# A change to a kernel

A Trainium2 kernel in Tile for eight cores. Each change is traced through the code before it is run; then its result is given, and at the end why.

## The inputs

From the reference program:

~~~python
kernel_name = 'mk_macaron_d1_jaxref_r8_71a774'
~~~

The reference program's inputs, by name, type and shape, before any split over the cores:

~~~text
L0_attn_x: bfloat16 [2, 2048, 256]
L0_attn_conv_w: bfloat16 [3, 256, 192]
L0_attn_conv_b: bfloat16 [192]
L0_attn_wq: bfloat16 [64, 8, 64]
L0_attn_bq: bfloat16 [8, 64]
L0_attn_wk: bfloat16 [64, 8, 64]
L0_attn_bk: bfloat16 [8, 64]
L0_attn_wv: bfloat16 [64, 8, 64]
L0_attn_bv: bfloat16 [8, 64]
L0_attn_wo: bfloat16 [8, 64, 64]
L0_attn_bo: bfloat16 [64]
L0_attn_proj_w: bfloat16 [64, 256]
L0_attn_proj_b: bfloat16 [256]
L0_ffn_gate_up_proj: bfloat16 [8, 352, 256]
L0_ffn_down_proj: bfloat16 [8, 256, 176]
L0_ffn_router_w: bfloat16 [8, 256]
~~~

## The kernel

This version passes the check below.

~~~python
import numpy as np
import concourse.bass as bass
import concourse.tile as tile
from concourse import mybir
BF = mybir.dt.bfloat16
FH = mybir.dt.float16
F32 = mybir.dt.float32
ACTF = mybir.ActivationFunctionType
ALU = mybir.AluOpType
AX = mybir.AxisListType
GROUPS = [list(range(8))]
def input_shard_spec():
    every = ("core_a", "core_b", "hbm")
    return {"L0_attn_x": ("core_a", ("core_b", "hbm"), None),
            "L0_ffn_gate_up_proj": (every, None, None),
            "L0_ffn_down_proj": (every, None, None)}
def kernel(tc, ins, outs):
    nc = tc.nc
    V, S, G, T, DS = nc.vector, nc.scalar, nc.gpsimd, nc.tensor, nc.sync
    ins = {k: v[tuple(slice(None) for _ in v.shape)] for k, v in ins.items()}
    x = ins["L0_attn_x"]
    out = outs[0][:, :, :]
    with tc.sbuf_pool(name="const", bufs=1) as cp, \
            tc.sbuf_pool(name="work", bufs=2) as wp, \
            tc.psum_pool(name="ps", bufs=1) as pp:
        label = [""]
        def ps(shape, dt, *_):
            n = int(np.prod(shape[1:]))
            t = pp.tile([128, 512 if dt == F32 else 1024], dt, tag="r", bufs=8, name="ps" + label[0])
            v = t[0:shape[0], 0:n]
            if len(shape) == 3:
                v = v.rearrange("p (a b) -> p a b", a=shape[1])
            elif len(shape) == 4:
                v = v.rearrange("p (a b c) -> p a b c", a=shape[1], b=shape[2])
            return v
        wz = cp.tile([128, 512], BF, name="wz")
        V.memset(wz[:], 0.0)
        def ident(dt, name):
            t = cp.tile([128, 128], dt, name=name)
            G.memset(t[:], 0.0)
            G.affine_select(out=t[:], in_=t[:], compare_op=ALU.not_equal, fill=1.0, base=0,
                            pattern=[[-1, 128]], channel_multiplier=1)
            return t
        idb = ident(BF, "idb")
        idh = ident(FH, "idh")
        tb = cp.tile([128, 1], F32, name="tb")
        V.memset(tb[:], 0.0)
        S.activation(out=tb[:], in_=tb[:], func=ACTF.Silu)
        mh = cp.tile([128, 2], F32, name="mh")
        V.memset(mh[:], -0.5)
        gsrc = ins["L0_ffn_gate_up_proj"][0, :, :].rearrange("(g h) d -> h g d", g=2)
        HC = [(0, 128), (128, 176)]
        gn = []
        for h0, h1 in HC:
            t = cp.tile([h1 - h0, 2, 256], BF, name="gn%d" % h0)
            DS.dma_start(out=t[:], in_=gsrc[h0:h1, :, :])
            gn.append(t)
        xv = x.rearrange("a (t p) d -> p (a t) d", p=128)
        xs = [None] * 4
        for half in (1, 0):
            t = cp.tile([128, 2, 256], BF, name="xs%d" % half)
            S.dma_start(out=t[:], in_=xv[:, half * 2:half * 2 + 2, :])
            xs[half * 2], xs[half * 2 + 1] = t[:, 0, :], t[:, 1, :]
        dnn = cp.tile([128, 2, 176], BF, name="dnn")
        DS.dma_start(out=dnn[:], in_=ins["L0_ffn_down_proj"][0, :, :].rearrange("(t p) h -> p t h", p=128))
        rwn = cp.tile([8, 256], BF, name="rwn")
        S.dma_start(out=rwn[:], in_=ins["L0_ffn_router_w"])
        wqkv = cp.tile([64, 3, 512], BF, name="wqkv")
        won = cp.tile([128, 4, 64], BF, name="won")
        pw = cp.tile([64, 256], BF, name="pw")
        for i, n in enumerate(("wq", "wk", "wv")):
            (DS, S)[i % 2].dma_start(out=wqkv[:, i, :], in_=ins["L0_attn_" + n].rearrange("d h k -> d (h k)"))
        S.dma_start(out=won[:], in_=ins["L0_attn_wo"].rearrange("h k o -> (h k) o").rearrange("(c p) o -> p c o", p=128))
        S.dma_start(out=pw[:], in_=ins["L0_attn_proj_w"])
        bqv = cp.tile([128, 2, 4], BF, name="bqv")
        cb = cp.tile([128, 2], BF, name="cb")
        bo = cp.tile([64, 1], BF, name="bo")
        pbn = cp.tile([1, 256], BF, name="pbn")
        with nc.allow_non_contiguous_dma(reason="small bias columns"):
            DS.dma_start(out=bqv[:, 0, :], in_=ins["L0_attn_bq"].rearrange("h k -> (h k)").rearrange("(c p) -> p c", p=128))
            DS.dma_start(out=bqv[:, 1, :], in_=ins["L0_attn_bv"].rearrange("h k -> (h k)").rearrange("(c p) -> p c", p=128))
            DS.dma_start(out=bo[:], in_=ins["L0_attn_bo"].unsqueeze(1))
            DS.dma_start(out=pbn[:], in_=ins["L0_attn_proj_b"].unsqueeze(0))
            cbs = ins["L0_attn_conv_b"]
            DS.dma_start(out=cb[0:64, 0:1], in_=cbs[64:128].unsqueeze(1))
            DS.dma_start(out=cb[64:128, 0:1], in_=cbs[64:128].unsqueeze(1))
            DS.dma_start(out=cb[0:64, 1:2], in_=cbs[0:64].unsqueeze(1))
            DS.dma_start(out=cb[64:128, 1:2], in_=cbs[128:192].unsqueeze(1))
        cw = cp.tile([128, 3, 2, 192], BF, name="cw")
        for t in range(3):
            DS.dma_start(out=cw[:, t, :, :],
                         in_=ins["L0_attn_conv_w"][t, :, :].rearrange("(k p) c -> p k c", p=128))
        pid = DS.partition_id()
        selt = np.zeros((8, 8), np.float32)
        for r in range(8):
            if r % 4:
                selt[r, r - 1] = 1.0
        seld = nc.inline_tensor(selt, name="halo_sel")
        hsel = cp.tile([128, 8], F32, name="hsel")
        DS.dma_start(out=hsel[:], in_=seld[bass.ds(pid, 1), :].partition_broadcast(128))
        def ln_stats(src, tag):
            n = len(src)
            st = wp.tile([128, n, 6], F32, tag="st" + tag, name="st", bufs=4)
            mv = wp.tile([128, n, 2], F32, tag="mv" + tag, name="mv", bufs=4)
            for t in range(n):
                V.bn_stats(out=st[:, t, :], in_=src[t])
                V.bn_aggr(out=mv[:, t, :], in_=st[:, t, :])
            rs = wp.tile([128, n], F32, tag="rs" + tag, name="rs", bufs=4)
            ve = wp.tile([128, n], F32, tag="ve" + tag, name="ve", bufs=4)
            G.tensor_scalar(out=ve[:], in0=mv[:, :, 1], scalar1=1e-5, scalar2=None, op0=ALU.add)
            G.tensor_tensor(out=rs[:], in0=ve[:], in1=mh[:, 0:n], op=ALU.pow)
            return mv, rs
        def norm(src, mv, rs, t, tag):
            h = wp.tile([128, 256], FH, tag="h" + tag, name="h", bufs=4)
            V.tensor_scalar(out=h[:], in0=src, scalar1=mv[:, t, 0:1], scalar2=rs[:, t:t + 1],
                            op0=ALU.subtract, op1=ALU.mult)
            return h
        def transpose_h(h):
            pt = ps([128, 2, 128], FH, "t", 2)
            for k in range(2):
                T.transpose(pt[:, k, :], h[:, k * 128:(k + 1) * 128], idh[:])
            return pt
        h1T = [cp.tile([128, 2, 128], FH, name="h1T%d" % i) for i in range(4)]
        xT = cp.tile([128, 2, 512], BF, name="xT")
        lnx = [None, None]
        def ln_x(half):
            lnx[half] = ln_stats([xs[half * 2], xs[half * 2 + 1]], "a%d" % half)
            yield
            h = [norm(xs[half * 2 + c], lnx[half][0], lnx[half][1], c, "a") for c in (1, 0)]
            yield
            for c in (1, 0):
                pt = transpose_h(h[1 - c])
                S.copy(out=h1T[half * 2 + c][:], in_=pt[:])
                yield
        selT = cp.tile([8, 8, 16], FH, name="selT")
        G.memset(selT[:], 0.0)
        G.affine_select(out=selT[:], in_=selT[:], compare_op=ALU.not_equal, fill=1.0, base=0,
                        pattern=[[-1, 8], [0, 16]], channel_multiplier=1)
        onesb = cp.tile([128, 128], BF, name="onesb")
        V.memset(onesb[:], 1.0)
        JG = [(0, 4), (4, 8), (8, 11)]
        ws = [cp.tile([128, (j1 - j0) * 64], BF, name="ws%d" % j0) for j0, j1 in JG]
        wT = [cp.tile([128, 8, (j1 - j0) * 64], BF, name="wT%d" % j0) for j0, j1 in JG]
        dsd = [cp.tile([h1 - h0, 256], BF, name="dsd%d" % h0) for h0, h1 in HC]
        dT = [cp.tile([128, (h1 - h0) // 16, 256], BF, name="dT%d" % h0) for h0, h1 in HC]
        def own_transpose():
            pts = []
            for i, (h0, h1) in enumerate(HC):
                pt = ps([128, 4, h1 - h0], BF)
                for k in range(2):
                    for g in range(2):
                        T.transpose(pt[:, k * 2 + g, :], gn[i][:, g, k * 128:(k + 1) * 128], idb[0:h1 - h0, 0:h1 - h0])
                pts.append(pt)
            for i, (j0, j1) in enumerate(JG):
                o = (j0 % 8) * 16
                (S.copy if i == 1 else V.tensor_copy)(
                    out=ws[i][:].rearrange("p (q c j) -> p c j q", q=16, c=4),
                    in_=pts[j0 // 8][:, :, o:o + (j1 - j0) * 16].rearrange("p c (j q) -> p c j q", q=16))
                inc = cc.remote_dma_broadcast_einops(wT[i][:], ws[i][:], remote_sem=cc.sems[5 + i], repeat="R p f -> S p R f")
                cc.wait_inc(cc.sems[5 + i], inc, acquire=[wT[i][:]])
            yield
            inc = 0
            for i, (h0, h1) in enumerate(HC):
                pt = ps([h1 - h0, 256], BF)
                for t in range(2):
                    T.transpose(pt[:, t * 128:(t + 1) * 128], dnn[:, t, h0:h1], idb[:])
                V.tensor_copy(out=dsd[i][:], in_=pt[:])
                inc += cc.remote_dma_broadcast_einops(dT[i][:].rearrange_multi_partition("(r q) j d -> r q j d", q=16), dsd[i][:],
                                                      remote_sem=cc.sems[8], repeat="R (j q) d -> S R q j d", sizes={"q": 16})
            cc.wait_inc(cc.sems[8], inc, acquire=[t[:] for t in dT])
            yield
        def w_tile(j, g, k):
            i = j // 4
            j0, j1 = JG[i]
            w = wT[i][:].rearrange("p e (i c) -> p (e i) c", i=16)
            return w[:, :, (k * 2 + g) * (j1 - j0) + j - j0]
        def router(lg, n, tag, res):
            m8 = wp.tile([128, n, 8], F32, tag="m8" + tag, name="m8", bufs=3)
            for t in range(n):
                V.max(out=m8[:, t, :], in_=lg[:, t, :])
            df = wp.tile([128, n], F32, tag="df" + tag, name="df", bufs=3)
            G.tensor_tensor(out=df[:], in0=m8[:, :, 0], in1=m8[:, :, 1], op=ALU.subtract)
            th = wp.tile([128, n], F32, tag="th" + tag, name="th", bufs=3)
            S.activation(out=th[:], in_=df[:], func=ACTF.Tanh, scale=0.5)
            hi = wp.tile([128, n], F32, tag="hi" + tag, name="hi", bufs=3)
            G.tensor_scalar(out=hi[:], in0=th[:], scalar1=0.5, scalar2=None, op0=ALU.mult)
            lo = wp.tile([128, n], F32, tag="lo" + tag, name="lo", bufs=3)
            G.tensor_scalar(out=lo[:], in0=th[:], scalar1=-0.25, scalar2=0.25, op0=ALU.mult, op1=ALU.add)
            g1 = wp.tile([128, n, 8], F32, tag="g1" + tag, name="g1", bufs=3)
            g2 = wp.tile([128, n, 8], F32, tag="g2" + tag, name="g2", bufs=3)
            cwt = wp.tile([128, n, 8], FH, tag="cwt" + tag, name="cwt", bufs=3)
            for t in range(n):
                G.tensor_scalar(out=g1[:, t, :], in0=lg[:, t, :], scalar1=m8[:, t, 0:1], scalar2=hi[:, t:t + 1],
                                op0=ALU.is_ge, op1=ALU.mult)
                G.tensor_scalar(out=g2[:, t, :], in0=lg[:, t, :], scalar1=m8[:, t, 1:2], scalar2=lo[:, t:t + 1],
                                op0=ALU.is_ge, op1=ALU.mult)
            G.tensor_tensor(out=cwt[:], in0=g1[:], in1=g2[:], op=ALU.add)
            yield
            pt = ps([8, n, 128], FH, "t", 2)
            for t in range(n):
                T.transpose(pt[:, t, :], cwt[:, t, :], idh[:])
            cT = wp.tile([8, n * 128], FH, tag="cT" + tag, name="cT", bufs=3)
            S.copy(out=cT[:], in_=pt[:].rearrange("e t p -> e (t p)"))
            yield
            px = ps([128, n * 128], F32, "t", 2)
            T.matmul(px[:], lhsT=selT[:].rearrange("e a b -> e (a b)"), rhs=cT[:], start=True, stop=True)
            cwx = wp.tile([128, n * 128], FH, tag="cwx" + tag, name="cwx", bufs=4)
            S.copy(out=cwx[:], in_=px[:])
            res.append(cwx)
        def gate_up(hT, act, silus, cwx, pool_groups):
            late = []
            def scale(gi, n, t, a):
                (G if gi in pool_groups else V).tensor_tensor(
                    out=a[:, 0:n, :], in0=t[:, 0:n, :], in1=cwx().unsqueeze(1).broadcast_to([128, n, 128]), op=ALU.mult)
            for gi, (j0, j1) in enumerate(JG):
                n = j1 - j0
                pg = ps([128, n, 128], F32)
                pu = ps([128, n, 128], F32)
                for pt, g in ((pg, 0), (pu, 1)):
                    for j in range(j0, j1):
                        for k in range(2):
                            T.matmul(pt[:, j - j0, :], lhsT=w_tile(j, g, k), rhs=hT[:, k, :],
                                     start=(k == 0), stop=(k == 1))
                sg = wp.tile([128, 4, 128], FH, tag="sg", name="sg", bufs=4)
                silus.append(S.activation(out=sg[:, 0:n, :], in_=pg[:], func=ACTF.Silu))
                t = wp.tile([128, 4, 128], FH, tag="su%d" % gi, name="su", bufs=4)
                V.tensor_tensor(out=t[:, 0:n, :], in0=sg[:, 0:n, :], in1=pu[:], op=ALU.mult)
                a = wp.tile([128, 4, 128], FH, tag="act%d" % gi, name="act", bufs=4)
                act.append(a)
                if cwx() is None:
                    late.append((gi, n, t, a))
                else:
                    scale(gi, n, t, a)
                yield
            for l in late:
                scale(*l)
            yield
        def down(act):
            pd = ps([128, 256], F32)
            for j in range(11):
                T.matmul(pd[:], lhsT=act[j // 4][:, j % 4, :], rhs=dT[j // 8][:, j % 8, :],
                         start=(j == 0), stop=(j == 10))
            return pd
        rwT = cp.tile([128, 2, 8], BF, name="rwT")
        def first_router():
            pt = ps([128, 2, 8], BF, "t", 2)
            for k in range(2):
                T.transpose(pt[:, k, :], rwn[:, k * 128:(k + 1) * 128], idb[0:8, 0:8])
            V.tensor_copy(out=rwT[:], in_=pt[:])
            for k in range(2):
                pt = ps([128, 512], BF, "t", 2)
                for t in range(4):
                    T.transpose(pt[:, t * 128:(t + 1) * 128], xs[t][:, k * 128:(k + 1) * 128], idb[:])
                S.copy(out=xT[:, k, :], in_=pt[:])
            yield
            pl = ps([128, 5, 8], F32, "t", 2)
            for k in range(2):
                T.matmul(pl[:, 4, :], lhsT=onesb[:], rhs=rwT[:, k, :], start=(k == 0), stop=(k == 1))
            for t in range(4):
                for k in range(2):
                    T.matmul(pl[:, t, :], lhsT=xT[:, k, t * 128:(t + 1) * 128], rhs=rwT[:, k, :],
                             start=(k == 0), stop=(k == 1))
            csw = cp.tile([128, 8], F32, name="csw")
            V.tensor_copy(out=csw[:], in_=pl[:, 4, :])
            lg = wp.tile([128, 4, 8], F32, name="lg")
            for hh in range(2):
                sl = slice(hh * 2, hh * 2 + 2)
                mv, rs = lnx[hh]
                V.tensor_tensor(out=lg[:, sl, :], in0=mv[:, :, 0:1].broadcast_to([128, 2, 8]),
                                in1=csw[:].unsqueeze(1).broadcast_to([128, 2, 8]), op=ALU.mult)
                V.tensor_tensor(out=lg[:, sl, :], in0=pl[:, sl, :], in1=lg[:, sl, :], op=ALU.subtract)
                V.tensor_tensor(out=lg[:, sl, :], in0=lg[:, sl, :], in1=rs[:].unsqueeze(2).broadcast_to([128, 2, 8]), op=ALU.mult)
            yield
            yield from router(lg, 4, "a", cwx1)
            yield
        wqT = cp.tile([128, 4, 128], BF, name="wqT")
        wkT = cp.tile([128, 4, 2, 64], BF, name="wkT")
        wvT = cp.tile([128, 4, 2, 64], BF, name="wvT")
        am = cp.tile([128, 4, 128], FH, name="am")
        ub = cp.tile([128, 4], F32, name="ub")
        wop = cp.tile([128, 4, 256], FH, name="wop")
        bm = cp.tile([128, 4, 256], FH, name="bm")
        cst = cp.tile([128, 256], F32, name="cst")
        cbf = cp.tile([128, 2], F32, name="cbf")
        cwa = cp.tile([128, 3, 2, 2, 2, 64], BF, name="cwa")
        kbd = [cp.tile([128, 2, 128], FH, name="kbd%d" % b) for b in range(4)]
        vb = [cp.tile([128, 65], FH, name="vb%d" % b) for b in range(4)]
        mq = cp.tile([128, 128], BF, name="mq")
        def attn_consts():
            for t in [wqT, wkT, wvT] + kbd:
                V.memset(t[:], 0.0)
            for b in range(4):
                V.memset(vb[b][:, 64:65], 1.0)
            G.memset(mq[:], 0.0)
            G.affine_select(out=mq[:], in_=mq[:], compare_op=ALU.is_ge, fill=-1e9, base=0,
                            pattern=[[-1, 128]], channel_multiplier=1)
        def filler():
            while True:
                pwm = ps([128, 512], F32)
                T.matmul(pwm[:], lhsT=wz[:, 0:128], rhs=wz[:], start=True, stop=True)
                yield
        def conv_consts():
            G.tensor_copy(out=cbf[:], in_=cb[:])
            G.tensor_copy(out=cwa[:, :, :, 0, 0, :], in_=cw[:, :, :, 64:128])
            G.tensor_copy(out=cwa[:, :, :, 0, 1, :], in_=cw[:, :, :, 64:128])
            G.tensor_copy(out=cwa[:, :, :, 1, 0, :], in_=cw[:, :, :, 0:64])
            G.tensor_copy(out=cwa[:, :, :, 1, 1, :], in_=cw[:, :, :, 128:192])
            yield
        def attn_fold():
            for i, dst in ((0, wqT), (1, wkT), (2, wvT)):
                pt = ps([128, 4, 64], BF, "t", 2)
                for c in range(4):
                    T.transpose(pt[:, c, :], wqkv[:, i, c * 128:(c + 1) * 128], idb[0:64, 0:64])
                if i == 0:
                    V.tensor_copy(out=dst[:, :, 0:64], in_=pt[:])
                else:
                    V.tensor_copy(out=dst[0:64, :, 0, :], in_=pt[0:64, :, :])
                    V.tensor_copy(out=dst[64:128, :, 1, :], in_=pt[64:128, :, :])
                yield
            pt = ps([64, 4, 128], BF, "t", 2)
            for c in range(4):
                T.transpose(pt[:, c, :], won[:, c, :], idb[:])
            woT = cp.tile([64, 4, 128], BF, name="woT")
            S.copy(out=woT[:], in_=pt[:])
            yield
            pa = ps([128, 4, 128], F32, "t", 2)
            for c in range(4):
                T.matmul(pa[:, c, :], lhsT=wqT[:, c, :], rhs=wkT[:, c, :, :].rearrange("p a b -> p (a b)"),
                         start=True, stop=True)
            S.activation(out=am[:], in_=pa[:], func=ACTF.Copy, scale=0.125)
            yield
            for hh in range(2):
                pt = ps([128, 2, 256], F32, "t", 2)
                for c in range(2):
                    T.matmul(pt[:, c, :], lhsT=woT[:, hh * 2 + c, :], rhs=pw[:], start=True, stop=True)
                S.copy(out=wop[:, hh * 2:hh * 2 + 2, :], in_=pt[:])
            yield
            for hh in range(2):
                pt = ps([128, 2, 256], F32, "t", 2)
                for c in range(2):
                    T.matmul(pt[:, c, :], lhsT=wvT[:, hh * 2 + c, :, :].rearrange("p a b -> p (a b)"),
                             rhs=wop[:, hh * 2 + c, :], start=True, stop=True)
                S.copy(out=bm[:, hh * 2:hh * 2 + 2, :], in_=pt[:])
            yield
            pu_ = ps([128, 4], F32, "t", 2)
            for c in range(4):
                T.matmul(pu_[:, c:c + 1], lhsT=wkT[:, c, :, :].rearrange("p a b -> p (a b)"), rhs=bqv[:, 0, c:c + 1],
                         start=True, stop=True)
            V.tensor_scalar(out=ub[:], in0=pu_[:], scalar1=0.125, scalar2=None, op0=ALU.mult)
            yield
            pc = ps([128, 256], F32, "t", 2)
            for c in range(4):
                T.matmul(pc[:], lhsT=bqv[:, 1, c:c + 1].broadcast_to([128, 128]), rhs=wop[:, c, :],
                         start=(c == 0), stop=False)
            T.matmul(pc[:], lhsT=bo[:].broadcast_to([64, 128]), rhs=pw[:], start=False, stop=False)
            T.matmul(pc[:], lhsT=onesb[0:1, :], rhs=pbn[:], start=False, stop=True)
            S.copy(out=cst[:], in_=pc[:])
            yield
        x1 = [cp.tile([128, 256], F32, name="x1_%d" % b) for b in range(4)]
        xr = [cp.tile([128, 256], F32, name="xr_%d" % b) for b in range(4)]
        x2 = [cp.tile([128, 256], F32, name="x2_%d" % b) for b in range(4)]
        h2T = [cp.tile([128, 2, 130], FH, name="h2T%d" % b) for b in range(4)]
        h3T = [cp.tile([128, 2, 128], FH, name="h3T%d" % b) for b in range(4)]
        ob = [cp.tile([128, 256], BF, name="ob%d" % b) for b in range(4)]
        hall = cp.tile([128, 8, 4], FH, name="hall")
        hm = cp.tile([128, 4], FH, name="hm")
        oall = [cp.tile([128, 8, 256], BF, name="oall%d" % b) for b in range(4)]
        sil1, sil2, cwx1 = [], [], []
        def ffn1(b, after_down=None):
            act = []
            yield from gate_up(h1T[b], act, sil1, lambda: cwx1[0][:, b * 128:(b + 1) * 128] if cwx1 else None, (1,))
            pd = down(act)
            V.tensor_tensor(out=x1[b][:], in0=pd[:], in1=xs[b], op=ALU.add)
            G.tensor_tensor(out=xr[b][:], in0=x1[b][:], in1=cst[:], op=ALU.add)
            mv, rs = ln_stats([x1[b][:]], "b")
            yield
            h = norm(x1[b][:], mv, rs, 0, "b")
            yield
            pt = transpose_h(h)
            S.copy(out=h2T[b][:, :, 2:130], in_=pt[:])
            if b == 3:
                V.tensor_copy(out=hm[:].rearrange("p (k t) -> p k t", k=2), in_=pt[:, :, 126:128])
            else:
                V.tensor_copy(out=h2T[b + 1][:, :, 0:2], in_=pt[:, :, 126:128])
            yield
        exps = []
        def attention(b):
            pk = ps([128, 2, 128], F32, "t", 2)
            for m in (1, 0):
                i = 0
                for t in range(3):
                    for k in range(2):
                        T.matmul(pk[:, m, :], lhsT=cwa[:, t, k, m, :, :].rearrange("p a b -> p (a b)"),
                                 rhs=h2T[b][:, k, t:t + 128], start=(i == 0), stop=(i == 5))
                        i += 1
            qv = wp.tile([128, 128], FH, tag="qv", name="qv", bufs=4)
            S.activation(out=qv[:], in_=pk[:, 1, :], func=ACTF.Identity, bias=cbf[:, 1:2])
            for par in range(2):
                sl = slice(par * 64, par * 64 + 64)
                S.activation(out=kbd[b][sl, par, :], in_=pk[sl, 0, :], func=ACTF.Identity, bias=cbf[sl, 0:1])
            yield
            pq = ps([128, 4, 128], F32, "t", 2)
            for c in range(4):
                T.matmul(pq[:, c, :], lhsT=am[:, c, :], rhs=qv[:], start=True, stop=True)
            qt = wp.tile([128, 4, 128], FH, tag="qt", name="qt", bufs=4)
            V.tensor_tensor(out=qt[:, 0:2, :], in0=pq[:, 0:2, :], in1=ub[:, 0:2].unsqueeze(2).broadcast_to([128, 2, 128]), op=ALU.add)
            for c in (2, 3):
                S.activation(out=qt[:, c, :], in_=pq[:, c, :], func=ACTF.Identity, bias=ub[:, c:c + 1])
            pv = ps([128, 128], FH, "t", 2)
            T.transpose(pv[:], qv[:], idh[:])
            S.copy(out=vb[b][:, 0:64], in_=pv[:, 64:128])
            yield
            mn = wp.tile([128, 8], BF, tag="mn", name="mn", bufs=4)
            mm = wp.tile([128, 8, 128], BF, tag="mm", name="mm", bufs=4)
            for hh in range(2):
                sl = slice(hh * 4, hh * 4 + 4)
                mqb = mq[:].unsqueeze(1).broadcast_to([128, 4, 128])
                p1 = ps([128, 4, 128], F32)
                T.matmul(p1[:], lhsT=idb[:], rhs=mqb, start=True, stop=False)
                for c in range(2):
                    T.matmul(p1[:, c * 2:c * 2 + 2, :].rearrange("p a s -> p (a s)"), lhsT=qt[:, hh * 2 + c, :],
                             rhs=kbd[b][:].rearrange("p a s -> p (a s)"), start=False, stop=(c == 1))
                V.tensor_reduce(out=mn[:, sl], in_=p1[:], axis=AX.X, op=ALU.max, negate=True)
                (V if hh else G).tensor_tensor(out=mm[:, sl, :], in0=mqb, in1=mn[:, sl].unsqueeze(2).broadcast_to([128, 4, 128]), op=ALU.add)
            yield
            prs = []
            for par in range(2):
                p2 = ps([128, 4, 128], F32)
                T.matmul(p2[:], lhsT=kbd[b][:, par, :], rhs=qt[:].rearrange("p c q -> p (c q)"), start=True, stop=False)
                for c in range(4):
                    T.matmul(p2[:, c, :], lhsT=mm[:, c * 2 + par, :], rhs=idb[:], start=False, stop=(c == 3))
                pr = wp.tile([128, 4, 128], BF, tag="P%d" % par, name="P", bufs=4)
                exps.append(S.activation(out=pr[:], in_=p2[:], func=ACTF.Exp))
                prs.append(pr)
            yield
            cx = wp.tile([128, 4, 2, 64], FH, tag="cx", name="cx", bufs=4)
            for par in range(2):
                pcx = ps([128, 4, 65], F32)
                for c in range(4):
                    T.matmul(pcx[:, c, :], lhsT=prs[par][:, c, :], rhs=vb[b][:], start=True, stop=True)
                rd = wp.tile([128, 4], F32, tag="rd", name="rd", bufs=4)
                V.reciprocal(out=rd[:], in_=pcx[:, :, 64])
                V.tensor_tensor(out=cx[:, :, par, :], in0=pcx[:, :, 0:64], in1=rd[:].unsqueeze(2).broadcast_to([128, 4, 64]), op=ALU.mult)
            yield
            pt = ps([128, 4, 128], FH, "t", 2)
            for c in range(4):
                T.transpose(pt[:, c, :], cx[:, c, :, :].rearrange("p a d -> p (a d)"), idh[:])
            cxT = wp.tile([128, 4, 128], FH, tag="cxT", name="cxT", bufs=4)
            S.copy(out=cxT[:], in_=pt[:])
            yield
            po = ps([128, 256], F32, "d", 2)
            for c in range(4):
                T.matmul(po[:], lhsT=cxT[:, c, :], rhs=bm[:, c, :], start=(c == 0), stop=(c == 3))
            V.tensor_tensor(out=x2[b][:], in0=po[:], in1=xr[b][:], op=ALU.add)
            mv, rs = ln_stats([x2[b][:]], "c")
            yield
            h = norm(x2[b][:], mv, rs, 0, "c")
            yield
            pt = transpose_h(h)
            S.copy(out=h3T[b][:], in_=pt[:])
            yield
        cwx2 = [[] for _ in range(4)]
        def router2(b):
            pl2 = ps([128, 1, 8], F32)
            for k in range(2):
                T.matmul(pl2[:, 0, :], lhsT=h3T[b][:, k, :], rhs=rwT[:, k, :], start=(k == 0), stop=(k == 1))
            lg2 = wp.tile([128, 1, 8], F32, tag="lg2", name="lg2", bufs=4)
            S.copy(out=lg2[:], in_=pl2[:])
            yield from router(lg2, 1, "b", cwx2[b])
            yield
        def ffn2(b):
            act = []
            yield from gate_up(h3T[b], act, sil2, lambda: cwx2[b][0][:] if cwx2[b] else None, (1,) if b else ())
            pd = down(act)
            V.tensor_tensor(out=ob[b][:], in0=pd[:], in1=x2[b][:], op=ALU.add)
            for i, (p0, p1) in enumerate([(0, 128)] if b else [(0, 64), (64, 128)]):
                sem = cc.sems[9 if i else b]
                inc = cc.remote_dma_broadcast_einops(oall[b][p0:p1, :, :], ob[b][p0:p1, :], remote_sem=sem, repeat="R p f -> S p R f")
                cc.wait_inc(sem, inc, acquire=[oall[b][p0:p1, :, :]])
                (S if i else DS).dma_start(out=of[p0:p1, b, :, :], in_=oall[b][p0:p1, :, :])
            yield
        def nosync(after, before, why):
            tc.add_manual_dep(after.ins, before.ins.name,
                              mybir.DependencyInfo(mybir.DependencyClass.NoSync, mybir.DependencyReason.DATA), reason=why)
        of = out.rearrange("a t d -> (a t) d").rearrange("(r b p) d -> p b r d", r=8, p=128)
        def halo_send():
            inc = cc.remote_dma_broadcast_einops(hall[:], hm[:], remote_sem=cc.sems[4], repeat="R p f -> S p R f")
            cc.wait_inc(cc.sems[4], inc, acquire=[hall[:]])
            yield
        def halo_recv():
            hw_ = cp.tile([128, 8, 4], F32, name="hw_")
            V.tensor_tensor(out=hw_[:], in0=hall[:], in1=hsel[:].unsqueeze(2).broadcast_to([128, 8, 4]), op=ALU.mult)
            with nc.allow_low_precision(reason="one nonzero term"):
                V.tensor_reduce(out=h2T[0][:, :, 0:2], in_=hw_[:].rearrange("p r (k t) -> p k t r", k=2), axis=AX.X, op=ALU.add)
            yield
        plan = """
            z z z z z z z l1 l0 o r l1 l1 l1 o r w w w w r l0 w z l0 l0
            f3 w f2 w r f3 f2 r f3 w f2 f3 w f2 c f1 f3 f1 f2 f1 f1 f3 f0 f3 hs f2 f0 f1 f2 f0 f0 a3
            f1 f0 f1 a3 a2 f0 a3 a2 z f0 hr a1 a0 a2
            a1 a0 a3 a1 a2 a3 a0 a3 a1 a3 a2 a0 a2 a1 a3 a2 a1 a0 a3 a2 q3 a1 a0 g3 a2 q2 a0 a1 g3 a1 a0 q1 g3 a0
            q3 q0 g2 q3 q2 g3 g2 q2 g3 g2 q1 g2 g1 q1 q0 g2 g1 q0 g1 g1 g0 g1 g0 g0 g0 g0
        """.split()
        with tc.collective(replica_groups=GROUPS, sems=10,
                           shared_outs=[t[:] for t in [hall] + dT + oall + wT]) as cc:
            attn_consts()
            gens = {"l1": ln_x(1), "l0": ln_x(0), "o": own_transpose(),
                    "r": first_router(), "w": attn_fold(), "c": conv_consts(), "z": filler(), "hs": halo_send(), "hr": halo_recv()}
            for b in range(4):
                gens["f%d" % b], gens["a%d" % b], gens["g%d" % b] = ffn1(b), attention(b), ffn2(b)
                gens["q%d" % b] = router2(b)
            count = {}
            with tc.manual_schedule(engines={mybir.EngineType.Pool, mybir.EngineType.PE}):
                for k in plan:
                    count[k] = count.get(k, -1) + 1
                    label[0] = "%s_%d_" % (k, count[k])
                    next(gens[k], None)
            gens.pop("z")
            for k, g in gens.items():
                for _ in g:
                    print("left over", k)
            nosync(exps[0], sil1[-1], "exp table after silu")
            for e in exps:
                nosync(sil2[0], e, "silu table after exp")
~~~

## The check

Each version is built for the chip and then run in the instruction-level simulator with its race detector on. The run must end, and the outputs must be finite and agree with the reference within bounds. A version can fail by a data race, a semaphore race, a deadlock, NaN or inf, wrong values, a read of memory that it has not written, or a refusal by the build. The simulator fills memory that was never written with NaN and refuses most reads of bytes that still belong to an earlier tile. Tile gives a tile its slot at its first write; tiles of one tag take their slots in the order in which the code first writes them, while other ready work may be reordered; a deadlock over slots is found when the kernel is built. The race detector takes semaphore waits and drains, with what follows from them, as order. Queue order serves between TensorE's matmuls and transposes, except in the row-tile case below; on another engine it does not order a compute instruction's write after an earlier compute instruction's read, whatever the distance. It also counts as data races, when nothing orders them, two engines on one PSUM bank and 32-partition quadrant, reads included; two matmuls from different row tiles of one tiling mode into one bank and quadrant; and two Pool instructions in which different Q7 cores both read or both write the same 16 partitions, the cores being counted from each operand's start partition. A wait on an engine's compute instruction covers its earlier compute instructions. Most reads of SBUF or PSUM bytes last written under another tensor's name are refused, padding included.

## Change 1, to the kernel above

~~~diff
--- before.py
+++ after.py
@@ -178,23 +178,25 @@
             m8 = wp.tile([128, n, 8], F32, tag="m8" + tag, name="m8", bufs=3)
             for t in range(n):
                 V.max(out=m8[:, t, :], in_=lg[:, t, :])
+            E = G if n == 1 else V
             df = wp.tile([128, n], F32, tag="df" + tag, name="df", bufs=3)
-            G.tensor_tensor(out=df[:], in0=m8[:, :, 0], in1=m8[:, :, 1], op=ALU.subtract)
+            E.tensor_tensor(out=df[:], in0=m8[:, :, 0], in1=m8[:, :, 1], op=ALU.subtract)
+            yield
             th = wp.tile([128, n], F32, tag="th" + tag, name="th", bufs=3)
             S.activation(out=th[:], in_=df[:], func=ACTF.Tanh, scale=0.5)
             hi = wp.tile([128, n], F32, tag="hi" + tag, name="hi", bufs=3)
-            G.tensor_scalar(out=hi[:], in0=th[:], scalar1=0.5, scalar2=None, op0=ALU.mult)
+            E.tensor_scalar(out=hi[:], in0=th[:], scalar1=0.5, scalar2=None, op0=ALU.mult)
             lo = wp.tile([128, n], F32, tag="lo" + tag, name="lo", bufs=3)
-            G.tensor_scalar(out=lo[:], in0=th[:], scalar1=-0.25, scalar2=0.25, op0=ALU.mult, op1=ALU.add)
+            E.tensor_scalar(out=lo[:], in0=th[:], scalar1=-0.25, scalar2=0.25, op0=ALU.mult, op1=ALU.add)
             g1 = wp.tile([128, n, 8], F32, tag="g1" + tag, name="g1", bufs=3)
             g2 = wp.tile([128, n, 8], F32, tag="g2" + tag, name="g2", bufs=3)
             cwt = wp.tile([128, n, 8], FH, tag="cwt" + tag, name="cwt", bufs=3)
             for t in range(n):
-                G.tensor_scalar(out=g1[:, t, :], in0=lg[:, t, :], scalar1=m8[:, t, 0:1], scalar2=hi[:, t:t + 1],
+                E.tensor_scalar(out=g1[:, t, :], in0=lg[:, t, :], scalar1=m8[:, t, 0:1], scalar2=hi[:, t:t + 1],
                                 op0=ALU.is_ge, op1=ALU.mult)
-                G.tensor_scalar(out=g2[:, t, :], in0=lg[:, t, :], scalar1=m8[:, t, 1:2], scalar2=lo[:, t:t + 1],
+                E.tensor_scalar(out=g2[:, t, :], in0=lg[:, t, :], scalar1=m8[:, t, 1:2], scalar2=lo[:, t:t + 1],
                                 op0=ALU.is_ge, op1=ALU.mult)
-            G.tensor_tensor(out=cwt[:], in0=g1[:], in1=g2[:], op=ALU.add)
+            E.tensor_tensor(out=cwt[:], in0=g1[:], in1=g2[:], op=ALU.add)
             yield
             pt = ps([8, n, 128], FH, "t", 2)
             for t in range(n):
@@ -494,11 +496,11 @@
                 V.tensor_reduce(out=h2T[0][:, :, 0:2], in_=hw_[:].rearrange("p r (k t) -> p k t r", k=2), axis=AX.X, op=ALU.add)
             yield
         plan = """
-            z z z z z z z l1 l0 o r l1 l1 l1 o r w w w w r l0 w z l0 l0
-            f3 w f2 w r f3 f2 r f3 w f2 f3 w f2 c f1 f3 f1 f2 f1 f1 f3 f0 f3 hs f2 f0 f1 f2 f0 f0 a3
-            f1 f0 f1 a3 a2 f0 a3 a2 z f0 hr a1 a0 a2
-            a1 a0 a3 a1 a2 a3 a0 a3 a1 a3 a2 a0 a2 a1 a3 a2 a1 a0 a3 a2 q3 a1 a0 g3 a2 q2 a0 a1 g3 a1 a0 q1 g3 a0
-            q3 q0 g2 q3 q2 g3 g2 q2 g3 g2 q1 g2 g1 q1 q0 g2 g1 q0 g1 g1 g0 g1 g0 g0 g0 g0
+            z z z z z z z l1 l0 o r z l1 l1 z l1 o r z w w w w r l0
+            f3 r l0 f2 l0 w f3 r f2 w r f3 w f1 w f2 f3 w f2 c f1 f3 f1 f2 f1 f3 f0 f3 hs f2 f0 f1 f2 f0 a3
+            f1 f0 f0 f1 a3 a2 a3 f0 a2 z z f0 hr a1 a0 a2
+            a1 a0 a3 a1 a2 a3 a0 a1 a3 a2 a0 a3 a1 a2 a3 a1 a2 a0 a3 q3 a2 g3 a1 a0 a2 q2 g3 q3 a1 a0 g3 a1 q3 q1 a0 q2 g2 a0
+            q0 q3 g3 q2 g2 g3 q2 g2 g2 q1 g2 g1 q1 q0 g1 q1 q0 g1 g1 g0 q0 g1 g0 g0 g0 g0
         """.split()
         with tc.collective(replica_groups=GROUPS, sems=10,
                            shared_outs=[t[:] for t in [hall] + dT + oall + wT]) as cc:
@@ -509,7 +511,7 @@
                 gens["f%d" % b], gens["a%d" % b], gens["g%d" % b] = ffn1(b), attention(b), ffn2(b)
                 gens["q%d" % b] = router2(b)
             count = {}
-            with tc.manual_schedule(engines={mybir.EngineType.Pool, mybir.EngineType.PE}):
+            with tc.manual_schedule(engines={mybir.EngineType.Pool, mybir.EngineType.PE, mybir.EngineType.Activation}):
                 for k in plan:
                     count[k] = count.get(k, -1) + 1
                     label[0] = "%s_%d_" % (k, count[k])
~~~

### Trace

1. Hunks in order.
   - Router: `E = G if n == 1 else V`. The first router (n=4, tags "…a") moves from Pool to VectorE; the four second routers (n=1, tags "…b", `bufs=3`) stay on Pool. A new `yield` follows `df`, so Tanh and what follows it move to the next plan step.
   - Plan: three more `z` in line 1 and one more in line 3. There is one more `r` and one more `q` per block, and the f, l0, w, a, q and g entries are reordered. Tag "r" (8 PSUM banks) is taken in another order.
   - `manual_schedule` gains Activation, so ScalarE follows the plan's order, beside Pool and PE. No shape, semaphore or DMA changes.

2. Do the VectorE operands work? `df` is [128,4] F32 from `m8[:, :, 0]` and `m8[:, :, 1]`, both SBUF and both starting at partition 0. The `is_ge`/`mult` forms take `m8[:, t, 0:1]` and `hi[:, t:t + 1]` as pointer scalars, both F32, which meets the Trainium skill's VectorE rule that two [P, 1] scalars share a dtype. `cwt` is FH, a plain elementwise output, no accumulation. All inputs start in quadrant 0, so the two-quadrant hang has no first party. Read-after-write on VectorE is not safe by queue order alone, but Tile tracks each tile access and sets the waits. Closed.

3. Step counts against generators. Is some generator left unfinished, or read before it has produced?
   - `first_router`: rwT/xT, pl/lg, df, cwt, cT, px: six steps. The plan has r three times in line 1 and at positions 2, 8, 11 of line 2: six. `cwx1` is filled at position 11.
   - `router2`: pl2+df, cwt, cT, px: four. q3 sits at 20, 28, 33 of line 4 and 2 of line 5; q2 at 26, 36, then 4, 7; q1 at 34, then 10, 13, 16; q0 at 1, 14, 17, 21 of line 5. Four each.
   - `ln_x` has four: l1 four times in line 1; l0 twice in line 1 and at 3, 5 of line 2.
   - `attn_fold` has nine: w four times in line 1, then 6, 10, 13, 15, 18.
   - `ffn1` has seven: f3 at 1, 7, 12, 17, 22, 26, 28; f2 at 4, 9, 16, 19, 24, 30, 33; f1 at 14, 21, 23, 25, 32 and 1, 4 of line 3; f0 at 27, 31, 34 and 2, 3, 8, 12 of line 3.
   - `attention` has nine: a3 one in line 2, two in line 3, six in line 4; a2 three and six; a1 and a0 one and eight.
   - `ffn2` has five: g3 22, 27, 31, then 3, 6; g2 37, then 5, 8, 9, 11; g1 12, 15, 18, 19, 22; g0 20, 23 to 26.
   Nothing is left over.

4. Producer before consumer in code order, since Tile's dependences are recorded in that order.
   - f3 at 1 and f2 at 4 need h1T[3] and h1T[2], from l1's last two steps in line 1. f1 at 14 needs h1T[1], from l0 at 3; f0 follows l0 at 5.
   - r's second step reads `lnx[0]` and `lnx[1]`; `l1 l0` come first.
   - Weights: o's first step sends wT before f3; its second fills dT before the first `down` at 22.
   - `xr` reads `cst` at 22; w's ninth step writes it at 18.
   - hs at 29 reads `hm`, written by f3 at 28.
   - a3 at 35 reads h2T[3], whose columns 0:2 come from f2 at 33 and the rest from f3 at 28; `cwa` comes from c at 20.
   - a2 at 6 of line 3 needs f1's last step at 4; a1 needs f0's last step at 12; a0 comes after hr.
   - `scale` in f3's third step (12) already finds `cwx1`. f3's last gate_up step at 17 takes late groups 0 and 1. g3's late step (3) follows q3's last (2); g2's third (8) follows q2's last (7); g1's third (18) follows q1's (16); g0's second (23) follows q0's (21).
   No read precedes its write.

5. Does a fixed ScalarE order contradict the added edges? `nosync(exps[0], sil1[-1], ...)` needs the last first-FFN Silu before the first Exp. The last of those comes with f0's third step, at line 2 position 34; the first Exp is a3's fourth step, line 4 position 3. `nosync(sil2[0], e, ...)` needs every Exp before the first second-FFN Silu. The Exps stand at 3 (a3), 5 (a2), 8 (a1), 11 (a0); `sil2[0]` is g3's first at 22. Both edges run forward in plan order, so no cycle arises. Tanh for q3 now comes at 28, which costs at most a table load.

6. Slot waits with three engines in fixed order. A wait could close a cycle if a tile's last reader stood after the first write of the tile that needs its slot.
   - Tag "r": each PSUM tile is written and read inside one step; own_transpose holds two at once, others no more than a few of 8. `filler` tiles have no reader and free after the matmul. Banks are reused after release.
   - Router "b" tags, 3 slots: q0's m8 (line 5, 1) needs q3's m8, last read in q3's second step (line 4, 28). q0's df needs q3's df, read by Tanh at 28. q0's th, cwt and cT come at 14 and 17, when q3 has finished. The longer life of m8 and df is absorbed.
   - lg2 and cwxb have four slots for four tiles; cwxa one.
   - act0: f1 writes its tile at 14, before f3's late write at 17, but four slots hold four first-FFN tiles; the fifth, g3's, comes in line 5, after every first `down`. su tiles likewise: g3's su0 at line 4, 22 follows f3's scale.
   - sg is read by the VectorE multiply of the same step. Attention tags have one tile per block; rd's readers share its step.
   Every wait points backwards in code order.

7. Races. VectorE and ScalarE both read `pq` and `pts[0]` from one bank; the Trainium skill's PSUM page counts read against read on one bank and quadrant as a collision. The order in code (`V` first, then `S`) is kept by Tile's same-bank tracking, and the fixed ScalarE order agrees with it. Pool's remaining router operands all begin at partition 0, so each Q7 core keeps its own 16 partitions. All PE operands begin at row 0, so no second row tile appears.

8. Semaphores and collectives: sems 0 to 9 have the same senders and waits; sem 4 is still sent after `hm`. The ScalarE output DMA of `ffn2(0)` is the tail of the plan, so its wait holds back nothing later. Which engine issues the remote sends is not printed; in either case sends come before their waits, and all cores run one plan.

9. Weighing. The riskiest new element is the strict ScalarE order against the Exp/Silu edges and the 3-slot router tags; the plan places all four Exp steps (3, 5, 8, 11) before g3 at 22, and q3's second step before q0's first. Step 3's counts match exactly. The forecast is a pass.

Verdict before the run: it passes the check (chance of passing: 88 in 100).

### Result

The version passed the check.

## Why change 1 passed

A near version read memory that it had not written, or went out of bounds:

~~~text
concourse.bass_interp.WorkerFailure: Worker process crashed during simulation: 2 (exit code 1), 3 (exit code 1), 4 (exit code 1), 5 (exit code 1), 6 (exit code 1), 7 (exit code 1), 8 (exit code 1)
Worker 2 raised RuntimeError: Attempt to read data for sbuf tensor cst_190 (id: 51) accessed memory that's uninitialized
(The other workers' errors are in this exception's `raised`, and on stderr.)
~~~

From that version to this one:

~~~diff
--- before.py
+++ after.py
@@ -498,5 +498,5 @@
         plan = """
             z z z z z z z l1 l0 o r z l1 l1 z l1 o r z w w w w r l0
-            f3 r l0 f2 l0 w f3 r f2 w r f3 f1 w f2 f3 f2 w c f1 f3 f1 w f2 f1 f3 f0 f3 hs f2 f0 f1 f2 f0 a3
+            f3 r l0 f2 l0 w f3 r f2 w r f3 w f1 w f2 f3 w f2 c f1 f3 f1 f2 f1 f3 f0 f3 hs f2 f0 f1 f2 f0 a3
             f1 f0 f0 f1 a3 a2 a3 f0 a2 z z f0 hr a1 a0 a2
             a1 a0 a3 a1 a2 a3 a0 a1 a3 a2 a0 a3 a1 a2 a3 a1 a2 a0 a3 q3 a2 g3 a1 a0 a2 q2 g3 q3 a1 a0 g3 a1 q3 q1 a0 q2 g2 a0
~~~

The plan string is where this could most easily break: it sets the order in which the generators are traced, and a reader recorded before its writer does not wait for it. `cst` is written once, by `S.copy(out=cst[:], in_=pc[:])` in the ninth step of `attn_fold`. Its readers are `G.tensor_tensor(out=xr[b][:], in0=x1[b][:], in1=cst[:], op=ALU.add)` in the fifth step of each `ffn1`. Line 1 of the plan holds four `w`. In this version line 2 has the rest at positions 6, 10, 13, 15 and 18, so `cst` is written at 18. The first fifth step is f3's at 22 (f3 at 1, 7, 12, 17, 22).

The near version differs only in that line. There `w` stands at 6, 10, 14, 18 and 23, while f3's fifth step is at 21, so `xr[3]` reads `cst` two entries before its write. That fits "Attempt to read data for sbuf tensor cst_190 ... accessed memory that's uninitialized". The message names the tensor but not the reader; the Pool add is the only instruction in the code that reads `cst`. The deciding rule comes from the code and the message: an add such as this one may not read memory that was never written, and the plan alone places the writer first. The kernel before the change kept it too: ninth `w` at 13, f3's fifth at 17.

On a chip. No chip run of this version is shown, and a pass in the simulator leaves that open.

The trace in hindsight. The forecast was right. Step 4 decided it, with "`xr` reads `cst` at 22; w's ninth step writes it at 18"; the near version shows that this is the place that breaks. Step 9 ranked the Exp/Silu edges and router slots higher.

Step 1 is false: "three more `z` in line 1". The old line has 8 and the new one 10, so two more. The step, position and slot counts in steps 3 to 6 recount correctly.

Step 8 left an unprinted point open: which engine issues the remote sends. The pass settles for this check, whose build finds a deadlock over slots, that the fixed ScalarE order, the Exp/Silu edges and the three-slot router tags do not deadlock.

To carry over. When a plan string that orders generators is rearranged, number the steps of each generator and check for every once-written constant that its writing step stands before the first reading step.
